# Gated quantized context product and normalized eight-bit feed-forward, both with residual adds

A Trainium2 kernel in raw Bass, and a series of changes to it. Each change is traced through the code, then its result is given.

For each of two batches the kernel normalizes and quantizes eight row tiles of `X`, multiplies them by a context quantized in two-tile granules, adds the gated product into `X`, then normalizes again and multiplies an fp16 high/low split by eight-bit weights. ScalarE scales and recenters, VectorE takes statistics, rounds and drains PSUM, GpSimd computes the normalization factors and the first batch's granule sums, and the sync queue issues nearly all loads, transposes and stores. Context granules arrive in the four `stage` slots and in eight `far` slots that alias `KW` until the weights are loaded, and land as two chunk slots in `A2`. Counting semaphores alone order the queues: `c_scaled`, `c_rounded` and `a2_ready` follow the context granules, `u_scaled`, `u_rounded`, `a1_ready` and `a1_turned` the row tiles, and `y_ready` and `y_taken` the four PSUM product banks.

## The inputs

The reference program's inputs, by name, type and shape:

~~~text
x: float32 [2, 1024, 2048]
ctx_4096: float32 [2, 2048, 2048]
g_xattn: float32 [1]
g_ffn: float32 [1]
L0_xattn_x1_scale: float32 [1]
L0_xattn_x1_zp: float32 [1]
L0_xattn_x2_scale: float32 [1]
L0_xattn_x2_zp: float32 [1]
L0_ffn_kernel: bool [2048, 2048]
L0_ffn_scale: float32 []
~~~

## The kernel

This version passes the check below.

~~~python
from contextlib import ExitStack
import concourse.bass as bass
from concourse import mybir
def gated_quant_ffn_kernel(nc, x, ctx_in, g_attn, g_ffn, x1_scale, x1_zp, x2_scale, x2_zp, kw, kw_scale, out):
    F32, BF16, F16, F8, U8 = (mybir.dt.float32, mybir.dt.bfloat16, mybir.dt.float16,
                              mybir.dt.float8e4, mybir.dt.uint8)
    ALU, ACT = mybir.AluOpType, mybir.ActivationFunctionType
    AX = mybir.AxisListType
    B, S, D = x.shape
    K = ctx_in.shape[1]
    P = 128
    MT = S // P
    KT = K // P
    W = 512
    NC = D // W
    UK = W // P
    GK = 2
    NG = KT // GK
    EXC = round(D * 0.8)
    INH = -4.0
    EPS = 1e-5
    HS = 1024.0
    MAGIC = 1.5 * 2.0 ** 23
    QMAX = 255.0
    x_t = x.rearrange("b (m p) n -> b m p n", p=P)
    out_t = out.rearrange("b (m p) n -> b m p n", p=P)
    ctx_t = ctx_in.rearrange("b (t p) n -> b p t n", p=P)
    kw_t = kw.rearrange("(t p) n -> p t n", p=P)
    st = ExitStack()
    with st:
        def sb(name, shape, dt):
            return st.enter_context(nc.sbuf_tensor(name, shape, dt))
        def pb(name, shape, dt):
            return st.enter_context(nc.psum_tensor(name, shape, dt))
        def sem(name):
            return st.enter_context(nc.semaphore(name))
        X = sb("X", [P, MT, D], F32)
        A1T = sb("A1T", [P, KT, MT, P], BF16)
        A2 = sb("A2", [P, 2, KT, W], BF16)
        KW = sb("KW", [P, KT, D], F8)
        XT = sb("XT", [P, 2, NC, 2, UK, P], F16)
        stage = sb("stage", [P, 4, GK, W], F32)
        uf = sb("uf", [P, 2, W], F32)
        a1 = sb("a1", [P, 2, W], BF16)
        xn = sb("xn", [P, W], F32)
        hl = sb("hl", [P, 2, 2, W], F16)
        uw = XT[:, :, :, :, :, :].rearrange("p a c h t q -> p (a c h t q)").bitcast(F32)\
            .rearrange("p (a n) -> p a n", n=D)
        aw = [uf[:, :, :].rearrange("p a n -> p (a n)").bitcast(BF16),
              hl[:, :, :, :].rearrange("p a h n -> p (a h n)").bitcast(BF16)]
        acc = sb("acc", [P, GK, W], F16)
        sums = [acc[:, :, :],
                xn[:, :].bitcast(F16).rearrange("p (a n) -> p a n", a=GK)]
        ones = sb("ones", [P, P], F16)
        bn = sb("bn", [P, 2, NC, 6], F32)
        mv1 = sb("mv1", [P, 2, 2], F32)
        mv2 = sb("mv2", [P, 2, 2], F32)
        w1 = sb("w1", [P, 2, 4], F32)
        w2 = sb("w2", [P, 2, 4], F32)
        rs1 = sb("rs1", [P, 2, NC], F32)
        rsum = sb("rsum", [P, 1], F32)
        beta = sb("beta", [P, MT], F32)
        par = sb("par", [P, 32], F32)
        ksc = sb("ksc", [P, 1], F32)
        gate_t = sb("gate_t", [P, 1], F32)
        pcon = sb("pcon", [P, 4], F32)
        CONSTS = 6
        Y = [pb(f"Y{i}", [P, W], F32) for i in range(4)]
        corr = pb("corr", [P, NC, W], F32)
        kw_u8 = KW[:, :, :].bitcast(U8)
        KH = KT // 2
        far = KW[:, :, :].rearrange("p t n -> p (t n)").bitcast(F32)\
            .rearrange("p (s a n) -> p s a n", a=GK, n=W)
        NEAR, FAR = 4, 8
        def staged(g):
            return far[:, g - NEAR] if NEAR <= g < NEAR + FAR else stage[:, g % NEAR]
        (S1, S2, Z1, Z2, GA, GF, KS, R1, R2, C1, C2, D1, D2, N1, N2, TA, TF, AL, AD1, AD2, AK,
         AF) = range(22)
        def pc(i):
            return par[:, i:i + 1]
        scale_in = sem("scale_in")
        gain_in = sem("gain_in")
        x_first = [sem(f"x_first{m}") for m in range(MT)]
        x_next = [sem(f"x_next{i}") for i in range(2)]
        ctx_arrived = [sem(f"ctx_arrived{i}") for i in range(4)]
        far_arrived = [sem(f"far_arrived{i}") for i in range(FAR)]
        kw_in = [sem(f"kw_in{i}") for i in range(2)]
        out_stored = [sem(f"out_stored{i}") for i in range(2)]
        const_ready = sem("const_ready")
        const_step = sem("const_step")
        tanh_ready = sem("tanh_ready")
        par_step = sem("par_step")
        recip_ready = sem("recip_ready")
        center_ready = sem("center_ready")
        par_ready = sem("par_ready")
        kw_ready = sem("kw_ready")
        c_scaled = sem("c_scaled")
        c_rounded = sem("c_rounded")
        a2_ready = sem("a2_ready")
        first_sums = sem("first_sums")
        acc_ready = sem("acc_ready")
        acc_zeroed = sem("acc_zeroed")
        corr_raw = sem("corr_raw")
        corr_ready = sem("corr_ready")
        bn1_parts = sem("bn1_parts")
        var1_ready = sem("var1_ready")
        w1_ready = sem("w1_ready")
        u_scaled = sem("u_scaled")
        u_rounded = sem("u_rounded")
        a1_ready = sem("a1_ready")
        a1_turned = [sem(f"a1_turned{i}") for i in range(2)]
        rsum_ready = sem("rsum_ready")
        beta_ready = sem("beta_ready")
        bn2_parts = sem("bn2_parts")
        var2_ready = sem("var2_ready")
        w2_ready = sem("w2_ready")
        hi_ready = sem("hi_ready")
        xn_ready = sem("xn_ready")
        lo_ready = sem("lo_ready")
        xt_turned = [sem(f"xt_turned{i}") for i in range(2)]
        y_ready = sem("y_ready")
        pre_ready = sem("pre_ready")
        y_taken = sem("y_taken")
        pool_step = sem("pool_step")
        block = st.enter_context(nc.Block())
        half = MT // 2
        first_groups = [(0, 0), (0, 1), (1, 0), (0, 2), (1, 1), (1, 2), (0, 3), (1, 3), (0, 4), (0, 5), (0, 6),
                        (0, 7), (1, 4), (1, 5), (1, 6), (1, 7)]
        def g1(b, c, m):
            if b == 0 and c < 2:
                return first_groups.index((c, m))
            return b * 2 * MT * NC + c * MT + m
        def g2(b, m, q):
            return (2 * b + 1) * MT * NC + NC * m + q
        def a2_users_done(C):
            b, c = divmod(C, NC)
            return g1(b, c, MT - 1) + 1
        def units(L, q=0):
            return L if isinstance(L, int) and L < MT else L * NC + (q - MT * (NC - 1))
        def a1_turns(L, q=0):
            if isinstance(L, int) and L < MT:
                return 16 * (L // 2)
            return L * (8 * NC) + (16 * (q // 2) - 8 * NC * MT + 8 * MT)
        def xt_turns(b, T, q):
            return T * (8 * NC) + (8 * NC * MT * b + 16 * (q // 2))
        PRE_SPANS = [{2: (0, 3), 3: (3, 4)}, {1: (0, 2), 2: (2, 3), 3: (3, 4)}]
        PRES = [MT * len(spans) for spans in PRE_SPANS]
        LO, HI = 2, MT - 2
        def kw_factor(t):
            return 1.0 if (t + 1) * P <= EXC else INH if t * P >= EXC else ksc[:, :]
        def slots(eng, slot):
            for m in range(LO):
                slot(m, m)
            with eng.Fori(0, (HI - LO) // 2) as i:
                m = i * 2 + LO
                slot(m, LO)
                slot(m + 1, LO + 1)
            for m in range(HI, MT):
                slot(m, m)
        @block.sync
        def _(sp):
            def load_x(m):
                sp.dma_start(X[:, m, :], x_t[0, m]).then_inc(x_first[m], 16)
            def load_ctx(g, j=None):
                C, jj = divmod(g, NG)
                b, c = divmod(C, NC)
                if g >= NEAR + FAR:
                    sp.wait_ge(a2_ready, g - 3 if g >= 2 * NEAR + FAR else g - NEAR - FAR + 1)
                arrived = far_arrived[g - NEAR] if NEAR <= g < NEAR + FAR else ctx_arrived[g % NEAR]
                sp.dma_start(staged(g), ctx_t[b, :, jj * GK:(jj + 1) * GK, c * W:(c + 1) * W])\
                    .then_inc(arrived, 16)
            def load_kw(h):
                sp.wait_ge(a2_ready, NEAR + FAR)
                sp.dma_start(kw_u8[:, h * KH:(h + 1) * KH, :], kw_t[:, h * KH:(h + 1) * KH, :])\
                    .then_inc(kw_in[h], 16)
            def turn_tile(L):
                sp.wait_ge(a1_ready, units(L) + 1)
                sp.dma_start_transpose(A1T[:, :, L, :], aw[L % 2]).then_inc(a1_turned[L % 2], 16)
            def turn_a1(L, m, q):
                sp.wait_ge(a1_ready, units(L, q) + 1)
                sp.dma_start_transpose(A1T[:, q * UK:(q + 1) * UK, m, :], a1[:, q % 2])\
                    .then_inc(a1_turned[q % 2], 16)
            def turn_hl(b, T, q, p):
                if q == 0 and (not isinstance(T, int) or b or T >= 2):
                    sp.wait_ge(y_ready, T * NC + (g2(b, 0, 0) - NC) if not isinstance(T, int) or T >= 2
                               else g2(b - 1, MT - 2 + T, NC - 1) + 1)
                sp.wait_ge(lo_ready, T * NC + (b * MT * NC + q + 1))
                sp.dma_start_transpose(XT[:, p, q].rearrange("p h t c -> p (h t) c"),
                                       hl[:, q % 2].rearrange("p h n -> p (h n)"))\
                    .then_inc(xt_turned[q % 2], 16)
            load_x(0)
            sp.wait_ge(scale_in, 16 * 4)
            load_x(1)
            for i, t in ((GA, g_attn), (GF, g_ffn), (KS, kw_scale)):
                sp.dma_start(pc(i), t.rearrange("(a b) -> a b", a=1).broadcast_to([P, 1])).then_inc(gain_in, 16)
            for g in range(4, 8):
                load_ctx(g)
            turn_tile(0)
            load_ctx(8)
            load_ctx(9)
            load_x(2)
            load_ctx(10)
            load_ctx(11)
            turn_tile(1)
            load_ctx(12)
            load_ctx(13)
            load_x(3)
            load_ctx(14)
            load_ctx(15)
            load_x(4)
            turn_tile(2)
            load_x(5)
            turn_tile(3)
            load_x(6)
            turn_tile(4)
            load_x(7)
            for g in range(16, 20):
                load_ctx(g)
            turn_tile(5)
            load_kw(0)
            turn_tile(6)
            load_kw(1)
            turn_tile(7)
            for g in range(20, 4 * NG + 4):
                load_ctx(g)
            for q in range(NC):
                turn_hl(0, 0, q, 0)
            def store_out(b, m, par_):
                sp.wait_ge(y_taken, g2(b, m, NC - 1) + 1)
                sp.dma_start(out_t[b, m], X[:, m, :]).then_inc(out_stored[par_], 16)
            def stored(b, m, p):
                return 16 * (b * half) + 8 * (m - p + 2)
            def load_next(m, p):
                sp.wait_ge(out_stored[p], stored(0, m, p))
                sp.dma_start(X[:, m, :], x_t[1, m]).then_inc(x_next[p], 16)
            def turn_steps(b, m, s, q):
                if s < MT - 1:
                    if q == 0:
                        turn_hl(b, m + 1, 0, (s + 1) % 2)
                    if q < NC - 1:
                        turn_hl(b, m + 1, q + 1, (s + 1) % 2)
            def slot0(m, s):
                for q in range(NC):
                    turn_steps(0, m, s, q)
                    if s < LO:
                        load_ctx(4 * NG + NC * (s + 1) + q)
                    elif s < HI and q < 2:
                        load_ctx(5 * NG + NC + 2 * (s - LO) + q)
                    if s >= 1 and q == 0:
                        store_out(0, m - 1, (s - 1) % 2)
                    if s >= 1 and q == 1:
                        load_next(m - 1, (s - 1) % 2)
                    if s >= 2:
                        turn_a1(m + (MT - 2), m - 2, q)
            for m in range(MT):
                slot0(m, m)
            store_out(0, MT - 1, 1)
            turn_a1(2 * MT - 2, MT - 2, 0)
            turn_a1(2 * MT - 2, MT - 2, 1)
            load_next(MT - 1, 1)
            turn_a1(2 * MT - 2, MT - 2, 2)
            turn_a1(2 * MT - 2, MT - 2, 3)
            for q in range(NC):
                turn_a1(2 * MT - 1, MT - 1, q)
            for g in range(6 * NG + 4, 8 * NG):
                load_ctx(g)
            for q in range(NC):
                turn_hl(1, 0, q, 0)
            def slot1(m, s):
                for q in range(NC):
                    turn_steps(1, m, s, q)
                    if s >= 1 and q == 0:
                        p = (s - 1) % 2
                        sp.wait_ge(out_stored[p], stored(1, m - 3, p))
                        store_out(1, m - 1, p)
            for m in range(MT):
                slot1(m, m)
            sp.wait_ge(out_stored[1], stored(1, MT - 3, 1))
            for q, cols in ((NC - 2, slice(0, D - W)), (NC - 1, slice(D - W, D))):
                sp.wait_ge(y_taken, g2(1, MT - 1, q) + 1)
                sp.dma_start(out_t[1, MT - 1, :, cols], X[:, MT - 1, cols]).then_inc(out_stored[1], 16)
            sp.wait_ge(out_stored[0], 16 * MT)
            sp.wait_ge(out_stored[1], 16 * (MT + 1))
        @block.gpsimd
        def _(pool):
            nc.gpsimd.memset(ones[:, :], 1.0).then_inc(const_ready, 1)
            for i, v in enumerate((EPS, -0.5, HS, -HS)):
                nc.gpsimd.memset(pcon[:, i:i + 1], v).then_inc(const_ready, 1)
            nc.gpsimd.memset(ksc[:, :], 1.0).then_inc(const_step, 1)
            pool.wait_ge(const_step, 1)
            nc.gpsimd.affine_select(out=ksc[:, :], in_=ksc[:, :], compare_op=ALU.is_ge, fill=INH,
                                    base=EXC % P - 1, pattern=[[0, 1]], channel_multiplier=-1)\
                .then_inc(const_ready, 1)
            pool.wait_ge(const_ready, CONSTS)
            pool.wait_ge(recip_ready, 1)
            gt = nc.gpsimd.tensor_tensor
            def rstd1(L, p):
                pool.wait_ge(var1_ready, L + 1)
                if not isinstance(L, int) or L:
                    pool.wait_ge(w1_ready, L)
                w = w1[:, p]
                gt(w[:, 0:1], mv1[:, p, 1:2], pcon[:, 0:1], ALU.add).then_inc(pool_step, 1)
                yield
                gt(w[:, 1:2], w[:, 0:1], pcon[:, 1:2], ALU.pow).then_inc(pool_step, 1)
                yield
                if not isinstance(L, int) or L >= 2:
                    pool.wait_ge(u_scaled, units(L - 2, 3 if not isinstance(L, int) or L >= MT + 2 else 0) + 1)
                gt(w[:, 2:3], w[:, 1:2], pc(R1), ALU.mult).then_inc(pool_step, 1)
                yield
                gt(w[:, 0:1], w[:, 2:3], mv1[:, p, 0:1], ALU.mult).then_inc(pool_step, 1)
                yield
                gt(w[:, 3:4], pc(Z1), w[:, 0:1], ALU.subtract).then_inc(w1_ready, 1)
            def rstd2(T, p):
                pool.wait_ge(var2_ready, T + 1)
                if not isinstance(T, int) or T:
                    pool.wait_ge(w2_ready, T)
                w = w2[:, p]
                gt(w[:, 0:1], mv2[:, p, 1:2], pcon[:, 0:1], ALU.add).then_inc(pool_step, 1)
                yield
                gt(w[:, 1:2], w[:, 0:1], pcon[:, 1:2], ALU.pow).then_inc(pool_step, 1)
                yield
                if not isinstance(T, int) or T >= 2:
                    pool.wait_ge(hi_ready, T * NC - NC)
                    pool.wait_ge(lo_ready, T * NC - NC)
                gt(w[:, 2:3], w[:, 1:2], pcon[:, 2:3], ALU.mult).then_inc(pool_step, 1)
                yield
                gt(w[:, 0:1], w[:, 1:2], pcon[:, 3:4], ALU.mult).then_inc(pool_step, 1)
                yield
                gt(w[:, 3:4], w[:, 0:1], mv2[:, p, 0:1], ALU.mult).then_inc(w2_ready, 1)
            def run(base, gen, n0):
                k = n0
                for _ in gen:
                    k += 1
                    pool.wait_ge(pool_step, base + k)
            def summed(*js):
                for c, j in js:
                    if j == 1:
                        if c >= 2:
                            pool.wait_ge(corr_raw, c - 1)
                    else:
                        pool.wait_ge(first_sums, c * (NG - 1) + j - 1)
                    pool.wait_ge(a2_ready, c * NG + j + 1)
                    left = sums[c % 2] if j > 1 else A2[:, c % 2, 0:GK, :]
                    gt(sums[c % 2], left, A2[:, c % 2, j * GK:(j + 1) * GK, :], ALU.add).then_inc(first_sums, 1)
            todo = [(c, j) for c in range(NC) for j in range(1, NG)]
            run(0, rstd1(0, 0), 0)
            for L in range(1, MT):
                summed(*todo[2 * L - 2:2 * L])
                run(4 * L, rstd1(L, L % 2), 0)
            summed(*todo[2 * MT - 2:])
            for T in range(2):
                run(4 * (MT + T), rstd2(T, T), 0)
            at = 4 * (MT + 2)
            def slot0(m, s):
                base = m * 8 + (at if s == 0 else at - 4 - 4 * (s - HI if s > HI else 0))
                if s < HI:
                    run(base, rstd2(m + 2, s % 2), 0)
                if s >= 1:
                    run(base, rstd1(m + (MT - 1), (s - 1) % 2), 4 if s < HI else 0)
            slots(nc.gpsimd, slot0)
            at += 4 * (HI + MT - 1)
            run(at, rstd1(2 * MT - 1, 1), 0)
            at += 4
            for T in range(2):
                run(at + 4 * T, rstd2(MT + T, T), 0)
            at += 8
            with nc.gpsimd.Fori(0, HI // 2) as i:
                for p in range(2):
                    run(i * 8 + at, rstd2(i * 2 + (MT + 2 + p), p), 4 * p)
        @block.scalar
        def _(act):
            for i, t in ((S1, x1_scale), (S2, x2_scale), (Z1, x1_zp), (Z2, x2_zp)):
                act.dma_start(pc(i), t.rearrange("(a b) -> a b", a=1).broadcast_to([P, 1])).then_inc(scale_in, 16)
            for g in range(4):
                act.dma_start(stage[:, g], ctx_t[0, :, g * GK:(g + 1) * GK, 0:W]).then_inc(ctx_arrived[g], 16)
            act.wait_ge(scale_in, 16 * 4)
            act.wait_ge(recip_ready, 1)
            def ctx_scale(g, s):
                if isinstance(g, int) and NEAR <= g < NEAR + FAR:
                    act.wait_ge(far_arrived[g - NEAR], 16)
                    src = staged(g)
                else:
                    act.wait_ge(ctx_arrived[s], 16 if isinstance(g, int) and g < NEAR else (g - s) * 4 + (16 - 4 * FAR))
                    src = stage[:, s]
                nc.scalar.activation(src, src, ACT.Relu, bias=pc(Z2), scale=pc(R2)).then_inc(c_scaled, 1)
            def ctx_center(g, s, slot, j):
                act.wait_ge(c_rounded, g + 1)
                nc.scalar.activation(A2[:, slot, bass.ds(j * GK, GK), :], stage[:, s], ACT.Identity,
                                     bias=pc(N2)).then_inc(a2_ready, 1)
            def a2_free(C):
                if C >= 2:
                    act.wait_ge(y_ready, a2_users_done(C - 2))
                    if C - 2 < NC:
                        act.wait_ge(first_sums, (NG - 1) * (C - 1))
                    else:
                        act.wait_ge(acc_ready, NG * (C - 1 - NC))
            def scale(*gs):
                for g in gs:
                    ctx_scale(g, g % 4)
            def center(*gs):
                for g in gs:
                    C, j = divmod(g, NG)
                    if j == 0:
                        a2_free(C)
                    ctx_center(g, g % 4, C % 2, j)
            def quantized(C):
                g = C * NG
                center(*range(g, g + 4))
                scale(*range(g + 4, g + 8))
                center(*range(g + 4, g + 8))
            def tile_scale(L):
                act.wait_ge(w1_ready, L + 1)
                if L >= 2:
                    act.wait_ge(a1_ready, L - 1)
                nc.scalar.activation(uw[:, L % 2], X[:, L, :], ACT.Relu, bias=w1[:, L % 2, 3:4],
                                     scale=w1[:, L % 2, 2:3]).then_inc(u_scaled, 1)
            def tile_center(L):
                act.wait_ge(u_rounded, L + 1)
                if L >= 2:
                    act.wait_ge(a1_turned[L % 2], a1_turns(L))
                    act.wait_ge(beta_ready, L - 1)
                nc.scalar.activation(aw[L % 2], uw[:, L % 2], ACT.Identity, bias=pc(N1),
                                     accum_out=rs1[:, L % 2, 0:1]).then_inc(a1_ready, 1)
            def u_scale(L, q, p, m):
                if q == 0:
                    act.wait_ge(w1_ready, L + 1)
                act.wait_ge(a1_ready, units(L, q) - 1 if q >= 2 or not isinstance(L, int) or L > MT else MT)
                nc.scalar.activation(uf[:, q % 2], X[:, m, q * W:(q + 1) * W], ACT.Relu,
                                     bias=w1[:, p, 3:4], scale=w1[:, p, 2:3]).then_inc(u_scaled, 1)
            def u_center(L, q, p):
                act.wait_ge(u_rounded, units(L, q) + 1)
                act.wait_ge(a1_turned[q % 2], a1_turns(L, q))
                if q == 0:
                    act.wait_ge(beta_ready, L - 1)
                nc.scalar.activation(a1[:, q % 2], uf[:, q % 2], ACT.Identity, bias=pc(N1),
                                     accum_out=rs1[:, p, q:q + 1]).then_inc(a1_ready, 1)
            def ln1_tile(L):
                m, p = L % MT, L % 2
                u_scale(L, 0, p, m)
                for q in range(1, NC):
                    u_scale(L, q, p, m)
                    u_center(L, q - 1, p)
                u_center(L, NC - 1, p)
            def hi(b, T, q, p):
                if q == 0:
                    act.wait_ge(w2_ready, T + (b * MT + 1))
                if not isinstance(T, int) or b or T or q >= 2:
                    act.wait_ge(xt_turned[q % 2], xt_turns(b, T, q))
                nc.scalar.activation(hl[:, q % 2, 0], X[:, T, q * W:(q + 1) * W], ACT.Identity,
                                     bias=w2[:, p, 3:4], scale=w2[:, p, 2:3]).then_inc(hi_ready, 1)
            def convert_kw(*tiles):
                for t in tiles:
                    act.wait_ge(kw_in[t // KH], 16)
                    nc.scalar.activation(KW[:, t, :], kw_u8[:, t, :], ACT.Copy, scale=kw_factor(t),
                                         saturate=False).then_inc(kw_ready, 1)
            scale(0, 1, 2, 3)
            tile_scale(0)
            scale(4)
            act.wait_ge(gain_in, 16 * 3)
            nc.scalar.activation(par[:, TA:TF + 1], par[:, GA:GF + 1], ACT.Tanh).then_inc(tanh_ready, 1)
            act.wait_ge(center_ready, 1)
            tile_center(0)
            scale(5, 6, 7)
            tile_scale(1)
            scale(8, 9)
            tile_center(1)
            scale(10, 11)
            tile_scale(2)
            scale(12, 13)
            tile_center(2)
            scale(14, 15)
            for L in range(3, MT):
                tile_scale(L)
                tile_center(L)
            scale(16, 17, 18, 19)
            scale(*range(20, 28))
            convert_kw(0, 1)
            quantized(3)
            convert_kw(*range(2, KT - 4))
            for q in range(NC):
                hi(0, 0, q, 0)
                convert_kw(KT - 4 + q)
            hi(0, 1, 0, 1)
            def split_steps(b, m, s, q):
                if q < NC - 1:
                    if s < MT - 1:
                        hi(b, m + 1, q + 1, (s + 1) % 2)
                elif s < MT - 2:
                    hi(b, m + 2, 0, s % 2)
            def slot0(m, s):
                for q in range(NC):
                    split_steps(0, m, s, q)
                    if s >= 2:
                        u_scale(m + (MT - 2), q, s % 2, m - 2)
                    if s < LO:
                        scale(4 * NG + NC * s + q)
                        center(4 * NG + NC * s + q)
                        if s == LO - 1 and q == NC - 1:
                            a2_free(NC + 1)
                    elif s < HI and q in (1, 2):
                        j = (m - LO) * 2 + (q - 1)
                        sg = (5 * NG + 2 * (s - LO) + q - 1) % 4
                        ctx_scale(j + 5 * NG, sg)
                        ctx_center(j + 5 * NG, sg, 1, j)
                    if s >= 2:
                        u_center(m + (MT - 2), q, s % 2)
            slots(nc.scalar, slot0)
            scale(*range(6 * NG, 6 * NG + 4))
            ln1_tile(2 * MT - 2)
            ln1_tile(2 * MT - 1)
            quantized(6)
            scale(*range(7 * NG, 7 * NG + 4))
            quantized(7)
            for q in range(NC):
                hi(1, 0, q, 0)
            hi(1, 1, 0, 1)
            def slot1(m, s):
                for q in range(NC):
                    split_steps(1, m, s, q)
            slots(nc.scalar, slot1)
        @block.tensor
        def _(pe):
            pe.wait_ge(const_ready, CONSTS)
            def product1(b, c, m):
                C, y, L = b * NC + c, g1(b, c, m), b * MT + m
                if m:
                    pe.wait_ge(a2_ready, NG * (C + 1))
                if b == 0:
                    pe.wait_ge(a1_turned[m % 2], a1_turns(m) + 16)
                else:
                    for q in (NC - 2, NC - 1):
                        pe.wait_ge(a1_turned[q % 2], a1_turns(L, q) + 16)
                if y >= 4:
                    pe.wait_ge(y_taken, y - 3)
                for t in range(KT):
                    if m == 0 and t % GK == 0:
                        pe.wait_ge(a2_ready, NG * C + t // GK + 1)
                    last = nc.tensor.matmul(Y[y % 4][:, :], A1T[:, t, m, :], A2[:, C % 2, t, :],
                                            start=(t == 0), stop=(t == KT - 1))
                last.then_inc(y_ready, 1)
            def column_sums(C):
                if C >= NC:
                    pe.wait_ge(pre_ready, PRES[0])
                    pe.wait_ge(acc_ready, NG * (C + 1 - NC))
                else:
                    pe.wait_ge(first_sums, (NG - 1) * (C + 1))
                for t in range(GK):
                    src = acc[:, t, :] if C >= NC else sums[C % 2][:, t]
                    last = nc.tensor.matmul(corr[:, C % NC, :], ones[:, :], src,
                                            start=(t == 0), stop=(t == GK - 1))
                last.then_inc(corr_raw, 1)
            def product2(b, m, q, p):
                for t in range(KT):
                    if isinstance(m, int) and m == 0 and q == 0 and t % UK == 0:
                        u = t // UK
                        pe.wait_ge(xt_turned[u % 2], xt_turns(b, m, u) + 16)
                    for h in range(2):
                        last = nc.tensor.matmul(Y[q % 4][:, :], XT[:, p, t // UK, h, t % UK, :],
                                                KW[:, t, q * W:(q + 1) * W],
                                                start=(t == 0 and h == 0), stop=(t == KT - 1 and h == 1))
                last.then_inc(y_ready, 1)
            for c, m in first_groups:
                product1(0, c, m)
                if (c, m) in ((1, half - 1), (1, half)):
                    column_sums(0 if m < half else 1)
            for b in range(B):
                for c in range(2 if b == 0 else 0, NC):
                    for m in range(MT):
                        product1(b, c, m)
                        if m == 0 and b * NC + c > NC:
                            column_sums(b * NC + c)
                        if m == 0 and b == 0:
                            column_sums(c)
                def slot(m, s):
                    for q in range(NC):
                        pe.wait_ge(y_taken, m * NC + (g2(b, 0, q) - 3))
                        if q == 0 and s == 0:
                            if b == 0:
                                pe.wait_ge(kw_ready, KT)
                        elif q == 0:
                            for i in (NC - 2, NC - 1):
                                pe.wait_ge(xt_turned[i % 2], xt_turns(b, m, i) + 16)
                        if not isinstance(m, int):
                            nc.tensor.matmul(corr[:, NC - 1, 0:1], ones[:, :], ones[:, 0:1], start=True, stop=True)
                        product2(b, m, q, s % 2)
                    if b == 0 and s == LO - 1:
                        column_sums(NC)
                slots(nc.tensor, slot)
        @block.vector
        def _(dve):
            n = [0]
            def step(ins):
                n[0] += 1
                ins.then_inc(par_step, 1)
                dve.wait_ge(par_step, n[0])
            ts, tt = nc.vector.tensor_scalar, nc.vector.tensor_tensor
            dve.wait_ge(scale_in, 16 * 4)
            nc.vector.reciprocal(par[:, R1:R2 + 1], par[:, S1:S2 + 1]).then_inc(recip_ready, 1)
            def centers():
                z, c, d, ng = (par[:, i:i + 2] for i in (Z1, C1, D1, N1))
                step(ts(c, z, 0.0, QMAX, ALU.max, ALU.min))
                step(ts(c, c, MAGIC, None, ALU.add))
                step(ts(ng, c, -1.0, None, ALU.mult))
                step(ts(c, c, -MAGIC, None, ALU.add))
                tt(d, c, z, ALU.subtract).then_inc(center_ready, 1)
            def gains():
                dve.wait_ge(center_ready, 1)
                dve.wait_ge(gain_in, 16 * 3)
                dve.wait_ge(tanh_ready, 1)
                step(ts(pc(AL), pc(TA), pc(S1), pc(S2), ALU.mult, ALU.mult))
                step(ts(par[:, AD1:AD2 + 1], par[:, D1:D2 + 1], pc(AL), None, ALU.mult))
                ts(pc(AK), pc(AD1), pc(D2), float(K), ALU.mult, ALU.mult).then_inc(par_ready, 1)
                ts(pc(AF), pc(TF), pc(KS), 1.0 / HS, ALU.mult, ALU.mult).then_inc(par_ready, 1)
                dve.wait_ge(par_ready, 2)
            def gate(t):
                nc.vector.memset(t, 0.0)
            def stats(src, k, mv, parts, count, var_ready):
                if not isinstance(count, int) or count > 1:
                    dve.wait_ge(var_ready, count - 1)
                gate(mv)
                for q in range(NC):
                    last = nc.vector.bn_stats(bn[:, k, q], src[:, q * W:(q + 1) * W])
                last.then_inc(parts, 1)
                dve.wait_ge(parts, count)
                gate(gate_t[:, :])
                nc.vector.bn_aggr(mv, bn[:, k]).then_inc(var_ready, 1)
            def stats1(L, m, p, first=None):
                if first is not None:
                    dve.wait_ge(x_first[first], 16)
                else:
                    dve.wait_ge(x_next[p], (m - p) * 8 + 16)
                if not isinstance(L, int) or L >= 2:
                    dve.wait_ge(w1_ready, L - 1)
                stats(X[:, m], 0, mv1[:, p], bn1_parts, L + 1, var1_ready)
            def stats2(b, T, p):
                if isinstance(T, int):
                    dve.wait_ge(y_taken, g1(b, NC - 1, T) + 1)
                if not isinstance(T, int) or b or T >= 2:
                    dve.wait_ge(w2_ready, T + (b * MT - 1))
                    dve.wait_ge(lo_ready, T * NC + (b * MT - 1) * NC)
                stats(X[:, T], 1, mv2[:, p], bn2_parts, T + (b * MT + 1), var2_ready)
            def u_round(L, q):
                dve.wait_ge(u_scaled, units(L, q) + 1)
                ts(uf[:, q % 2], uf[:, q % 2], QMAX, MAGIC, ALU.min, ALU.add).then_inc(u_rounded, 1)
            def row_beta(L, m, p):
                if isinstance(L, int) and L < MT:
                    dve.wait_ge(a1_ready, L + 1)
                    src = rs1[:, p, 0:1]
                else:
                    dve.wait_ge(a1_ready, units(L, NC - 1) + 1)
                    dve.wait_ge(beta_ready, L)
                    nc.vector.reduce_sum(rsum[:, :], rs1[:, p], axis=AX.X).then_inc(rsum_ready, 1)
                    dve.wait_ge(rsum_ready, L - (MT - 1))
                    src = rsum[:, :]
                ts(beta[:, bass.ds(m, 1)], src, pc(AD2), pc(AK), ALU.mult, ALU.add).then_inc(beta_ready, 1)
            def tile_round(L):
                dve.wait_ge(u_scaled, L + 1)
                ts(uw[:, L % 2], uw[:, L % 2], QMAX, MAGIC, ALU.min, ALU.add).then_inc(u_rounded, 1)
            def ctx_round(g, s):
                dve.wait_ge(c_scaled, g + 1)
                src = staged(g) if isinstance(g, int) else stage[:, s]
                ts(src, src, QMAX, MAGIC, ALU.min, ALU.add).then_inc(c_rounded, 1)
            def rounded(*gs):
                for g in gs:
                    ctx_round(g, g % 4)
            def centered(*gs):
                for g in gs:
                    C, j = divmod(g, NG)
                    if j == 0 and C == 2:
                        dve.wait_ge(y_ready, a2_users_done(0))
                        dve.wait_ge(first_sums, NG - 1)
                    dve.wait_ge(c_rounded, g + 1)
                    ts(A2[:, C % 2, j * GK:(j + 1) * GK, :], staged(g), pc(N2), None, ALU.add)\
                        .then_inc(a2_ready, 1)
            def acc_zero(C):
                dve.wait_ge(corr_raw, C)
                nc.vector.memset(acc[:, :, :], 0.0).then_inc(acc_zeroed, 1)
                dve.wait_ge(acc_zeroed, C + 1 - NC)
            def ctx_sum(g, slot, j):
                dve.wait_ge(a2_ready, g + 1)
                if not isinstance(g, int) or g > NC * NG:
                    dve.wait_ge(acc_ready, g - NC * NG)
                tt(acc[:, :, :], acc[:, :, :], A2[:, slot, bass.ds(j * GK, GK), :], ALU.add)\
                    .then_inc(acc_ready, 1)
            def summed(*gs):
                for g in gs:
                    ctx_sum(g, g // NG % 2, g % NG)
            def ctx_granule(g):
                C, j = divmod(g, NG)
                if j == 0:
                    acc_zero(C)
                ctx_round(g, g % 4)
                if j:
                    summed(g - 1)
                if j == NG - 1:
                    summed(g)
            def scale_corr(C):
                dve.wait_ge(corr_raw, C + 1)
                cc = corr[:, C % NC, :]
                ts(cc, cc, pc(AD1), None, ALU.mult).then_inc(corr_ready, 1)
            def pre(b, c, m):
                first, end = PRE_SPANS[b][c]
                dve.wait_ge(corr_ready, b * NC + end)
                dve.wait_ge(beta_ready, b * MT + m + 1)
                if first < c:
                    dve.wait_ge(y_taken, g1(b, c - 1, m) + 1)
                xs = X[:, m, first * W:end * W]
                cs = corr[:, first:end, :].rearrange("p c n -> p (c n)")
                nc.vector.scalar_tensor_tensor(xs, xs, beta[:, m:m + 1], cs, ALU.add, ALU.add)\
                    .then_inc(pre_ready, 1)
            def take1(b, c, m):
                y = g1(b, c, m)
                if c in PRE_SPANS[b]:
                    dve.wait_ge(pre_ready, b * PRES[0] + MT * sorted(PRE_SPANS[b]).index(c) + m + 1)
                dve.wait_ge(y_ready, y + 1)
                xs = X[:, m, c * W:(c + 1) * W]
                nc.vector.scalar_tensor_tensor(xs, Y[y % 4][:, :], pc(AL), xs, ALU.mult, ALU.add)\
                    .then_inc(y_taken, 1)
            def take2(b, m, q):
                dve.wait_ge(y_ready, m * NC + (g2(b, 0, q) + 1))
                xs = X[:, m, q * W:(q + 1) * W]
                nc.vector.scalar_tensor_tensor(xs, Y[q % 4][:, :], pc(AF), xs, ALU.mult, ALU.add)\
                    .then_inc(y_taken, 1)
            def lo(b, T, q, p):
                tu = T * NC + (b * MT * NC + q)
                if q == 0:
                    dve.wait_ge(w2_ready, T + (b * MT + 1))
                if not isinstance(T, int) or b or T or q:
                    dve.wait_ge(lo_ready, tu)
                ts(xn[:, :], X[:, T, q * W:(q + 1) * W], mv2[:, p, 0:1], w2[:, p, 2:3],
                   ALU.subtract, ALU.mult).then_inc(xn_ready, 1)
                dve.wait_ge(xn_ready, tu + 1)
                dve.wait_ge(hi_ready, tu + 1)
                tt(hl[:, q % 2, 1], xn[:, :], hl[:, q % 2, 0], ALU.subtract).then_inc(lo_ready, 1)
            def groups(b, c, ms, beside=lambda m: None):
                ms = list(ms)
                if c in PRE_SPANS[b]:
                    pre(b, c, ms[0])
                for m, after in zip(ms, ms[1:] + [None]):
                    beside(m)
                    if after is not None and c in PRE_SPANS[b]:
                        pre(b, c, after)
                    take1(b, c, m)
            def beside_chunk(C, sums, ahead):
                g = C * NG
                rounds = {2: [g + 4], 3: [g + 5, g + 6], 4: [g + 7]}
                if ahead:
                    rounds.update({6: [g + 8, g + 9], 7: [g + 10, g + 11]})
                adds = {1: [g, g + 1], 2: [g + 2], 3: [g + 3], 4: [g + 4], 5: [g + 5], 6: [g + 6], 7: [g + 7]}
                def beside(m):
                    if sums and m == 0:
                        acc_zero(C)
                    rounded(*rounds.get(m, ()))
                    if sums:
                        summed(*adds.get(m, ()))
                return beside
            def stats_of(L):
                stats1(L, L, L % 2, first=L)
            stats_of(0)
            centers()
            def both(*gs):
                for g in gs:
                    rounded(g)
                    centered(g)
            both(0, 1, 2, 3)
            tile_round(0)
            stats_of(1)
            both(4, 5, 6, 7)
            tile_round(1)
            both(8, 9)
            gains()
            for L in range(2):
                row_beta(L, L, L)
            stats_of(2)
            both(10, 11)
            tile_round(2)
            both(12, 13)
            stats_of(3)
            row_beta(2, 2, 0)
            both(14, 15)
            taken = {3: 2, 4: 2, 5: 2, 6: 1, 7: 1}
            done = 0
            for L in range(3, MT):
                tile_round(L)
                if L + 1 < MT:
                    stats_of(L + 1)
                row_beta(L, L, L % 2)
                for c, m in first_groups[done:done + taken[L]]:
                    take1(0, c, m)
                done += taken[L]
            rounded(16, 17, 18, 19)
            for c, m in first_groups[done:first_groups.index((1, half))]:
                take1(0, c, m)
            plan = {half: ([], [16, 17, 18, 19]), half + 1: ([20, 21],) * 2, half + 2: ([22, 23],) * 2,
                    half + 3: ([24, 25, 26, 27], [])}
            def third_chunk(m):
                rounded(*plan[m][0])
                centered(*plan[m][1])
            groups(0, 1, range(half, MT), third_chunk)
            for c in range(3):
                scale_corr(c)
            groups(0, 2, range(MT), beside_chunk(3, sums=False, ahead=False))
            def last_chunk(b):
                scale_corr(b * NC + NC - 1)
                def split(m):
                    if 0 < m <= 2:
                        stats2(b, m - 1, m - 1)
                    if m >= MT - NC:
                        lo(b, 0, m - (MT - NC), 0)
                groups(b, NC - 1, range(MT), split)
                lo(b, 1, 0, 1)
            last_chunk(0)
            def split_steps(b, m, s, q):
                if s < MT - 2 and q == 2:
                    stats2(b, m + 2, s % 2)
                if q < NC - 1:
                    if s < MT - 1:
                        lo(b, m + 1, q + 1, (s + 1) % 2)
                elif s < MT - 2:
                    lo(b, m + 2, 0, s % 2)
                if q:
                    take2(b, m, q - 1)
                elif s:
                    take2(b, m - 1, NC - 1)
            def slot0(m, s):
                for q in range(NC):
                    split_steps(0, m, s, q)
                    if s < LO:
                        ctx_granule(4 * NG + NC * s + q)
                    elif s < HI and q in (1, 2):
                        j = (m - LO) * 2 + (q - 1)
                        sg = (5 * NG + 2 * (s - LO) + q - 1) % 4
                        ctx_round(j + 5 * NG, sg)
                        ctx_sum(j + 5 * NG, 1, j)
                    if s >= 2:
                        u_round(m + (MT - 2), q)
                    if q == NC - 1 and s >= 1:
                        stats1(m + (MT - 1), m - 1, (s - 1) % 2)
                if s == LO - 1:
                    acc_zero(NC + 1)
                if s >= 2:
                    row_beta(m + (MT - 2), m - 2, s % 2)
            slots(nc.vector, slot0)
            take2(0, MT - 1, NC - 1)
            for q in range(NC):
                u_round(2 * MT - 2, q)
            row_beta(2 * MT - 2, MT - 2, 0)
            groups(1, 0, range(2))
            stats1(2 * MT - 1, MT - 1, 1)
            groups(1, 0, [2])
            for q in range(NC):
                u_round(2 * MT - 1, q)
            row_beta(2 * MT - 1, MT - 1, 1)
            groups(1, 0, range(3, MT), lambda m: rounded(6 * NG + m - NC) if m >= NC else None)
            scale_corr(NC)
            scale_corr(NC + 1)
            groups(1, 1, range(MT), beside_chunk(6, sums=True, ahead=True))
            scale_corr(NC + 2)
            groups(1, 2, range(MT), beside_chunk(7, sums=True, ahead=False))
            last_chunk(1)
            def slot1(m, s):
                for q in range(NC):
                    split_steps(1, m, s, q)
            slots(nc.vector, slot1)
            take2(1, MT - 1, NC - 1)
_INS = ["x", "ctx_4096", "g_xattn", "g_ffn", "L0_xattn_x1_scale", "L0_xattn_x1_zp", "L0_xattn_x2_scale",
        "L0_xattn_x2_zp", "L0_ffn_kernel", "L0_ffn_scale"]
def kernel(**inputs):
    import numpy as np
    import concourse.bacc as bacc
    from concourse.bass_utils import run_bass_kernel_spmd
    nc = bacc.Bacc("TRN2", target_bir_lowering=False, num_devices=1)
    arrays, args = {}, []
    for name in _INS:
        a = np.ascontiguousarray(inputs[name])
        if a.ndim == 0:
            a = a.reshape(1)
        arrays[f"in_{name}"] = a
        args.append(nc.dram_tensor(f"in_{name}", a.shape, mybir.dt.from_np(a.dtype), kind="ExternalInput").ap())
    shape = arrays["in_x"].shape
    out = nc.dram_tensor("out", shape, mybir.dt.float32, kind="ExternalOutput").ap()
    gated_quant_ffn_kernel(nc, *args, out)
    r = run_bass_kernel_spmd(nc, [arrays], core_ids=[0])
    return r.results[0]["out"]
~~~

## The check

Each version is built for the chip and then run in the instruction-level simulator with its race detector on. The run must end, and the outputs must be finite and agree with the reference within bounds. A version can fail by a data race (a PSUM bank conflict among them), a semaphore race, a deadlock, NaN or inf, wrong values, a read of memory that it has not written, or a refusal by the build. The simulator fills memory that was never written with NaN and refuses most reads of bytes that still belong to an earlier tile.

## Change 1, to the kernel above

~~~diff
--- before.py
+++ after.py
@@ -72,8 +72,11 @@
         far = KW[:, :, :].rearrange("p t n -> p (t n)").bitcast(F32)\
             .rearrange("p (s a n) -> p s a n", a=GK, n=W)
         NEAR, FAR = 4, 8
+        ROUND = NEAR + FAR
+        def in_far(g):
+            return isinstance(g, int) and g < 2 * ROUND and g % ROUND >= NEAR
         def staged(g):
-            return far[:, g - NEAR] if NEAR <= g < NEAR + FAR else stage[:, g % NEAR]
+            return far[:, g % ROUND - NEAR] if in_far(g) else stage[:, g % NEAR]
         (S1, S2, Z1, Z2, GA, GF, KS, R1, R2, C1, C2, D1, D2, N1, N2, TA, TF, AL, AD1, AD2, AK,
          AF) = range(22)
         def pc(i):
@@ -164,13 +167,13 @@
             def load_ctx(g, j=None):
                 C, jj = divmod(g, NG)
                 b, c = divmod(C, NC)
-                if g >= NEAR + FAR:
-                    sp.wait_ge(a2_ready, g - 3 if g >= 2 * NEAR + FAR else g - NEAR - FAR + 1)
-                arrived = far_arrived[g - NEAR] if NEAR <= g < NEAR + FAR else ctx_arrived[g % NEAR]
+                if g >= ROUND:
+                    sp.wait_ge(a2_ready, g - NEAR + 1 if g >= 2 * ROUND + NEAR else g - ROUND + 1)
+                arrived = far_arrived[g % ROUND - NEAR] if in_far(g) else ctx_arrived[g % NEAR]
                 sp.dma_start(staged(g), ctx_t[b, :, jj * GK:(jj + 1) * GK, c * W:(c + 1) * W])\
                     .then_inc(arrived, 16)
             def load_kw(h):
-                sp.wait_ge(a2_ready, NEAR + FAR)
+                sp.wait_ge(a2_ready, 2 * ROUND)
                 sp.dma_start(kw_u8[:, h * KH:(h + 1) * KH, :], kw_t[:, h * KH:(h + 1) * KH, :])\
                     .then_inc(kw_in[h], 16)
             def turn_tile(L):
@@ -207,21 +210,27 @@
             load_x(3)
             load_ctx(14)
             load_ctx(15)
+            turn_tile(2)
             load_x(4)
-            turn_tile(2)
             load_x(5)
             turn_tile(3)
             load_x(6)
+            load_x(7)
             turn_tile(4)
-            load_x(7)
             for g in range(16, 20):
                 load_ctx(g)
             turn_tile(5)
+            for g in range(20, 24):
+                load_ctx(g)
+            turn_tile(6)
+            for g in range(24, 28):
+                load_ctx(g)
+            turn_tile(7)
             load_kw(0)
-            turn_tile(6)
+            for g in range(28, 32):
+                load_ctx(g)
             load_kw(1)
-            turn_tile(7)
-            for g in range(20, 4 * NG + 4):
+            for g in range(32, 36):
                 load_ctx(g)
             for q in range(NC):
                 turn_hl(0, 0, q, 0)
@@ -344,10 +353,12 @@
                     gt(sums[c % 2], left, A2[:, c % 2, j * GK:(j + 1) * GK, :], ALU.add).then_inc(first_sums, 1)
             todo = [(c, j) for c in range(NC) for j in range(1, NG)]
             run(0, rstd1(0, 0), 0)
+            ahead, done = (0, 2, 4, 3, 2, 0, 1, 1), 0
             for L in range(1, MT):
-                summed(*todo[2 * L - 2:2 * L])
+                summed(*todo[done:done + ahead[L]])
+                done += ahead[L]
                 run(4 * L, rstd1(L, L % 2), 0)
-            summed(*todo[2 * MT - 2:])
+            summed(*todo[done:])
             for T in range(2):
                 run(4 * (MT + T), rstd2(T, T), 0)
             at = 4 * (MT + 2)
@@ -376,11 +387,12 @@
             act.wait_ge(scale_in, 16 * 4)
             act.wait_ge(recip_ready, 1)
             def ctx_scale(g, s):
-                if isinstance(g, int) and NEAR <= g < NEAR + FAR:
-                    act.wait_ge(far_arrived[g - NEAR], 16)
+                if in_far(g):
+                    act.wait_ge(far_arrived[g % ROUND - NEAR], 16 * (g // ROUND + 1))
                     src = staged(g)
                 else:
-                    act.wait_ge(ctx_arrived[s], 16 if isinstance(g, int) and g < NEAR else (g - s) * 4 + (16 - 4 * FAR))
+                    act.wait_ge(ctx_arrived[s], 16 * (g // ROUND + 1) if isinstance(g, int) and g < 2 * ROUND
+                                else (g - s) * 4 + (16 - 4 * 2 * FAR))
                     src = stage[:, s]
                 nc.scalar.activation(src, src, ACT.Relu, bias=pc(Z2), scale=pc(R2)).then_inc(c_scaled, 1)
             def ctx_center(g, s, slot, j):
@@ -469,14 +481,18 @@
             scale(12, 13)
             tile_center(2)
             scale(14, 15)
-            for L in range(3, MT):
-                tile_scale(L)
+            tile_scale(3)
+            tile_center(3)
+            tile_scale(4)
+            for L in range(4, MT):
+                if L + 1 < MT:
+                    tile_scale(L + 1)
                 tile_center(L)
-            scale(16, 17, 18, 19)
-            scale(*range(20, 28))
-            convert_kw(0, 1)
+                if L > 4:
+                    scale(2 * L + 6, 2 * L + 7)
+            scale(*range(22, 28))
             quantized(3)
-            convert_kw(*range(2, KT - 4))
+            convert_kw(*range(0, KT - 4))
             for q in range(NC):
                 hi(0, 0, q, 0)
                 convert_kw(KT - 4 + q)
@@ -778,24 +794,30 @@
             stats_of(3)
             row_beta(2, 2, 0)
             both(14, 15)
-            taken = {3: 2, 4: 2, 5: 2, 6: 1, 7: 1}
+            taken = {3: 2, 4: 2, 5: 2, 6: 2, 7: 1}
             done = 0
             for L in range(3, MT):
                 tile_round(L)
-                if L + 1 < MT:
-                    stats_of(L + 1)
+                if L == 3:
+                    stats_of(4)
+                if L + 2 < MT:
+                    stats_of(L + 2)
                 row_beta(L, L, L % 2)
                 for c, m in first_groups[done:done + taken[L]]:
                     take1(0, c, m)
                 done += taken[L]
-            rounded(16, 17, 18, 19)
-            for c, m in first_groups[done:first_groups.index((1, half))]:
+                if L > 5:
+                    rounded(2 * L + 4, 2 * L + 5)
+            left = first_groups[done:first_groups.index((1, half))]
+            for i, (c, m) in enumerate(left):
                 take1(0, c, m)
-            plan = {half: ([], [16, 17, 18, 19]), half + 1: ([20, 21],) * 2, half + 2: ([22, 23],) * 2,
-                    half + 3: ([24, 25, 26, 27], [])}
+                if i < 2:
+                    rounded(20 + 2 * i, 21 + 2 * i)
+            plan = {half: ([24, 25], [16, 17, 18, 19]), half + 1: ([26, 27], [20, 21, 22, 23])}
             def third_chunk(m):
-                rounded(*plan[m][0])
-                centered(*plan[m][1])
+                if m in plan:
+                    centered(*plan[m][1])
+                    rounded(*plan[m][0])
             groups(0, 1, range(half, MT), third_chunk)
             for c in range(3):
                 scale_corr(c)
~~~

The change reuses the eight `far` slots for granules 16 to 23, delays `load_kw` to match, and reorders loads, sums, tile steps and rounding on the sync, pool, scalar and vector queues. Two things are to be checked: whether every `far` slot has been read by `centered` before `load_ctx` or `load_kw` overwrites it, and whether each `a2_ready` count identifies the granules written when `centered` and `ctx_center` both increment it.

Granules 16 to 23 go into `far` slots 0 to 7, after granules 4 to 11. `load_ctx(g)` waits for `a2_ready` at `g - ROUND + 1`, 5 to 12, the increments of those very granules; `centered` alone makes them, on a queue the Trainium skill's PSUM page calls strict FIFO. `load_kw(0)` covers slots 0 to 3, granules 16 to 19. `load_kw(1)` follows `load_ctx(31)`, whose wait for 28 needs granule 27's scalar increment, rounded after granule 23 is centered. The slots are read in time.

`third_chunk(half)` runs `centered` for 16 to 19, then `rounded(24, 25)`; 20 to 23 are centered at `half + 1`. With `c_rounded` at 25, `ctx_center` for 24 needs only the loads of granules 25 to 27, which wait for `a2_ready` 16 at most, `y_ready` 16 and `first_sums` 14, and the sixteenth product awaits `y_taken` 12, reached earlier. ScalarE may therefore increment `a2_ready` between vector increments 20 and 24.

`load_kw(0)` waits for `2 * ROUND`, 24, which 23 vector increments plus granule 24's also meet. That DMA spares granule 23, but `product1(0, 2, 0)` awaits the same 24 and would multiply `A2` rows still holding granule 7.

Verdict: it fails with a semaphore race.

Result: the version failed with a semaphore race.

~~~text
SemaphoreRace: Activation (I-1094) increments semaphore 138:a2_ready from 24 to 25 and is not ordered after SP (I-121)'s wait for it >= 24, which can be met by DVE (I-5138) (incremented it to 21), DVE (I-5140) (incremented it to 22), DVE (I-5142) (incremented it to 23), DVE (I-5144) (incremented it to 24) and also by DVE (I-5138) (incremented it to 21), DVE (I-5140) (incremented it to 22), DVE (I-5142) (incremented it to 23) and this update: on hardware the wait may pass after either.
~~~

## Change 2, to the kernel above

~~~diff
--- before.py
+++ after.py
@@ -212,16 +212,22 @@
             load_x(5)
             turn_tile(3)
             load_x(6)
+            load_x(7)
             turn_tile(4)
-            load_x(7)
             for g in range(16, 20):
                 load_ctx(g)
             turn_tile(5)
+            for g in range(20, 24):
+                load_ctx(g)
+            turn_tile(6)
+            for g in range(24, 28):
+                load_ctx(g)
+            turn_tile(7)
             load_kw(0)
-            turn_tile(6)
+            for g in range(28, 32):
+                load_ctx(g)
             load_kw(1)
-            turn_tile(7)
-            for g in range(20, 4 * NG + 4):
+            for g in range(32, 36):
                 load_ctx(g)
             for q in range(NC):
                 turn_hl(0, 0, q, 0)
~~~

The change reorders the sync queue alone, issuing `load_x(7)` before `turn_tile(4)`, granules 20 to 27 before `turn_tile(7)`, and granules 28 to 31 between the two `load_kw` calls. Two things are to be checked: whether the `a2_ready` waits in `load_ctx` for granules 20 to 27 can be met without the `turn_tile` calls queued behind them, and whether `convert_kw` gets `kw_in` without a circular wait.

In the kernel's staging, granule 20 goes to `stage[:, 0]` after granule 16, so `load_ctx(20)` waits for `a2_ready` at `g - 3`, 17. That increment is `centered` of granule 16, which VectorE runs in `third_chunk(half)`, behind `take1` of the first twelve `first_groups`. The eleventh is `(0, 6)`: its `take1` needs `y_ready` 11, and `product1(0, 0, 6)` needs `a1_turned[0]` at `a1_turns(6) + 16`, 64. Tiles 0, 2 and 4 supply 48. The last 16 come from `turn_tile(6)`, now queued behind `load_ctx(20)`.

The circle closes: the sync queue waits for granule 16's centering, VectorE for the eleventh product, the tensor queue for tile 6's transpose, and that transpose for the sync queue. ScalarE stops too, because `scale` of granule 20 needs `ctx_arrived[0]` at 64 and three loads gave 48.

At `kw_in` there is no circle: `convert_kw(0, 1)` itself waits only for `load_kw(0)`, which stands before `load_ctx(28)`, and `load_kw(1)` needs granules 24 to 27 centered, work ahead of `convert_kw` of tile 8. The sync queue never gets that far.

Verdict: it deadlocks.

Result: the version deadlocked.

~~~text
DeadlockException: Deadlock detected!
simulate(): machine quiescent with 18 timeline(s) still parked — deadlock:
  core 0 I-101: parked on SemWait { wait: SyncWait { sync_type: semaphore, id: 138, ant_name: Some("a2_ready"), wait_mode: sem_ge_imm, wait_value: Some(17), wait_reg: None }, receive_overhead_ns: 0 }
  core 0 I-1076: parked on SemWait { wait: SyncWait { sync_type: semaphore, id: 112, ant_name: Some("ctx_arrived0"), wait_mode: sem_ge_imm, wait_value: Some(64), wait_reg: None }, receive_overhead_ns: 8 }
  core 0 I-1078: parked on DeviceAcquire { device: Engine { engine: Activation, component: WAIT_STAGE }, role: OTHER, parts: DeviceParts { mask: 65535, mode: 0 } }
  core 0 I-1080: parked on DeviceAcquire { device: Engine { engine: Activation, component: WAIT_STAGE }, role: OTHER, parts: DeviceParts { mask: 65535, mode: 0 } }
[cut]
~~~

## Change 3, to the kernel above

~~~diff
--- before.py
+++ after.py
@@ -778,24 +778,30 @@
             stats_of(3)
             row_beta(2, 2, 0)
             both(14, 15)
-            taken = {3: 2, 4: 2, 5: 2, 6: 1, 7: 1}
+            taken = {3: 2, 4: 2, 5: 2, 6: 2, 7: 1}
             done = 0
             for L in range(3, MT):
                 tile_round(L)
-                if L + 1 < MT:
-                    stats_of(L + 1)
+                if L == 3:
+                    stats_of(4)
+                if L + 2 < MT:
+                    stats_of(L + 2)
                 row_beta(L, L, L % 2)
                 for c, m in first_groups[done:done + taken[L]]:
                     take1(0, c, m)
                 done += taken[L]
-            rounded(16, 17, 18, 19)
-            for c, m in first_groups[done:first_groups.index((1, half))]:
+                if L > 5:
+                    rounded(2 * L + 4, 2 * L + 5)
+            left = first_groups[done:first_groups.index((1, half))]
+            for i, (c, m) in enumerate(left):
                 take1(0, c, m)
-            plan = {half: ([], [16, 17, 18, 19]), half + 1: ([20, 21],) * 2, half + 2: ([22, 23],) * 2,
-                    half + 3: ([24, 25, 26, 27], [])}
+                if i < 2:
+                    rounded(20 + 2 * i, 21 + 2 * i)
+            plan = {half: ([24, 25], [16, 17, 18, 19]), half + 1: ([26, 27], [20, 21, 22, 23])}
             def third_chunk(m):
-                rounded(*plan[m][0])
-                centered(*plan[m][1])
+                if m in plan:
+                    centered(*plan[m][1])
+                    rounded(*plan[m][0])
             groups(0, 1, range(half, MT), third_chunk)
             for c in range(3):
                 scale_corr(c)
~~~

The change reorders the vector queue alone, running `stats_of` one tile earlier, moving `rounded` for granules 16 to 27 forward, and centering granules 16 to 23 in two batches. Two things are to be checked: whether `c_scaled` can reach the count each `rounded` call in the tile loop awaits before later `tile_round` calls run, and whether granules 20 to 23 can reach `stage` before `centered` has read granules 16 to 19.

`rounded(2 * L + 4, 2 * L + 5)` at `L` = 6 rounds granules 16 and 17, and `ctx_round` first waits for `c_scaled` at 17. On the scalar queue `scale(16, 17, 18, 19)` stands after the whole loop of `tile_scale(L)` and `tile_center(L)` through tile 7, so `c_scaled` stays at 16 until that loop ends. `tile_center(7)` waits for `u_rounded` at 8. The eighth increment is `tile_round(7)`, in VectorE's next pass, behind the blocked `rounded`. VectorE waits for granule 16's scale, ScalarE for tile 7's rounding, and neither can move: seven tile roundings and sixteen granule scales are all that exist.

The second place holds another circle. `rounded(20 + 2 * i, 21 + 2 * i)` needs `scale` of granule 20, whose `load_ctx(20)` waits for `a2_ready` at 17. That is `centered` of granule 16, still in `third_chunk(half)`, later on the same vector queue.

The first circle is met first, since pass `L` = 6 precedes the loop over `left`. `turn_tile(7)`, which needs `a1_ready` at 8, stays blocked with it.

Verdict: it deadlocks.

Result: the version deadlocked.

~~~text
DeadlockException: Deadlock detected!
simulate(): machine quiescent with 18 timeline(s) still parked — deadlock:
  core 0 I-1065: parked on SemWait { wait: SyncWait { sync_type: semaphore, id: 148, ant_name: Some("u_rounded"), wait_mode: sem_ge_imm, wait_value: Some(8), wait_reg: None }, receive_overhead_ns: 4 }
  core 0 I-107: parked on SemWait { wait: SyncWait { sync_type: semaphore, id: 149, ant_name: Some("a1_ready"), wait_mode: sem_ge_imm, wait_value: Some(8), wait_reg: None }, receive_overhead_ns: 0 }
  core 0 I-2062: parked on SemWait { wait: SyncWait { sync_type: semaphore, id: 151, ant_name: Some("a1_turned1"), wait_mode: sem_ge_imm, wait_value: Some(64), wait_reg: None }, receive_overhead_ns: 12 }
[cut]
~~~
